# A change to a kernel

A Trainium2 kernel in raw Bass. Each change is traced through the code before it is run; then its result is given, and at the end why.

## The inputs

From the reference program:

~~~python
kernel_name = 'mk_decoder_postln_d1_seqx_r8_f287f1'
~~~

The reference program's inputs, by name, type and shape:

~~~text
x: float32 [32, 64, 128]
ctx_1024: float32 [32, 64, 128]
L0_attn_wq_sem: float32 [128, 64]
L0_attn_wk_sem: float32 [128, 64]
L0_attn_wq_geo: float32 [128, 64]
L0_attn_wk_geo: float32 [128, 64]
L0_attn_wv: float32 [128, 128]
L0_attn_wo: float32 [128, 128]
L0_attn_k_sem_null: float32 [64]
L0_attn_k_geo_null: float32 [64]
L0_attn_v_null: float32 [128]
L0_xattn_Wq: float32 [128, 128]
L0_xattn_bq: float32 [128]
L0_xattn_Wk: float32 [128, 128]
L0_xattn_bk: float32 [128]
L0_xattn_Wv: float32 [128, 128]
L0_xattn_bv: float32 [128]
L0_xattn_Wo: float32 [128, 128]
L0_xattn_bo: float32 [128]
L0_ffn_W1: float32 [8, 128, 512]
L0_ffn_b1: float32 [8, 512]
L0_ffn_W2: float32 [8, 512, 128]
L0_ffn_b2: float32 [8, 128]
L0_ffn_Wr: float32 [128, 8]
L0_ffn_br: float32 [8]
~~~

## The kernel

This version passes the check below. Parts that the changes do not touch are left out, as marked.

~~~python
from contextlib import ExitStack
import numpy as np
import concourse.bass as bass
from concourse import mybir
ALU = mybir.AluOpType
ACT = mybir.ActivationFunctionType
AX = mybir.AxisListType
F32 = mybir.dt.float32
BF16 = mybir.dt.bfloat16
I32 = mybir.dt.int32
U32 = mybir.dt.uint32
P = 128
B, T, D = 32, 64, 128
H, HD = 16, 8
E, F = 8, 512
NT = B * T // P
BPT = P // T
EPS = 1e-5
STRIPS, HPS = 4, 4
FC = F // P
SLOTS = (NT * P + E * (P - 1)) // P
REGION = NT * P + P
ROW = D + 2
NO_TOKEN = 1 << 20
SCALE = 0.5
# ... lines 26 to 33 stand in the diff
for _n, _w in CONSTS:
    COL[_n] = (_at, _at + _w)
    _at += _w
NCONST = _at
FIRST_CONSTS = COL["chan8"][0]
class Tile:
    def __init__(self, c, i=None, U=1):
        self.c, self.i, self.U = c, i, U
        self.n = c if i is None else i * U + c
    def __add__(self, k):
        return Tile(self.c + k, self.i, self.U)
    def ring(self, size):
        return self.c % size
    def turn(self, size):
        return self.c // size if self.i is None else self.i * (self.U // size) + self.c // size
def run_steps(eng, step, total, U, tail):
    looped = (total - tail) // U
    with eng.Fori(0, looped) as i:
        for c in range(U):
            step(Tile(c, i, U), False)
    for n in range(looped * U, total):
        step(Tile(n), True)
def decoder_layer(nc, a, out):
    with ExitStack() as ctx:
        def sb(name, shape, dt=F32):
            return ctx.enter_context(nc.sbuf_tensor(name, shape, dt))
        def sem(name):
            return ctx.enter_context(nc.semaphore(name))
# ... lines 62 to 72 stand in the diff
        x_all, ctxT = sb("x_all", [P, NT, D]), sb("ctxT", [P, B * T])
        pad_row = sb("pad_row", [P, ROW])
        token_ids = sb("token_ids", [P, NT], I32)
        def const(name, parts=P):
            lo, hi = COL[name]
# ... lines 78 to 93 stand in the diff
        stats2 = sb("stats2", [P, NT, 6])
        var_eps, rstd = sb("var_eps", [P, 2, NT]), sb("rstd", [P, 2, NT])
        sumT, sqk = sb("sumT", [P, 2, B]), sb("sqk", [P, 3, B])
# ... lines 97 to 114 left out
        gxT, hid, gel, gelT = sb("gxT", [P, 2, P]), sb("hid", [P, 2, F]), sb("gel", [P, 2, F]), sb("gelT", [P, 2, F])
        z, z_stats, z_mv, z_rstd = sb("z", [P, 2, D]), sb("z_stats", [P, 2, 6]), sb("z_mv", [P, 2, 2]), sb("z_rstd", [P, 2, 2])
        z_out = sb("z_out", [P, RING, D])
# ... lines 118 to 126 stand in the diff
            eps2_ready rstd2_ready x2_ready x2T_done x2T_ready logits_done lg_ready lmax_ready ld_ready lex_ready
            lsum_ready gate_ready eq_ready eqr_ready first_ready onehot_ready ranks_done counts_done slot1 slot2
            slot3 slots_ready cnt_ready row_at_ready empties_in route scattered scattered_last ef_ready e_ready
# ... lines 130 to 134 left out
        def count_first(eng, *values):
            values = [v if isinstance(v, int) else eng.to_reg(v) for v in values]
            eng.wait_ge(S["consts_in"], 16)
            return values if len(values) > 1 else values[0]
# ... lines 139 to 146 left out
        def circulants(engine, g):
            shape = [P, 4, 16, 8]
            engine.tensor_tensor(circ[:, 4 * g:4 * g + 4, :].rearrange("p t (a r) -> p t a r", r=8),
                                 const("band").rearrange("p (a r) -> p a r", r=8).unsqueeze(1).to_broadcast(shape),
                                 w_perm[:, :].rearrange("p (t r) -> p t r", r=8)[:, 4 * g:4 * g + 4, :].unsqueeze(2).to_broadcast(shape),
                                 ALU.mult).then_inc(S["circ_ready" if g == 0 else "circ_rest_ready"], 1)
        def add_empties(eng, experts_here):
            eng.wait_ge(S["cnt_ready"], 1)
# ... lines 155 to 169 stand in the diff
        def _(sp):
            def load_x(t):
                if t.i is not None or t.c >= 4:
                    sp.wait_ge(S["v_done"], t.n - 3)
                sp.dma_start(xT[:, t.ring(4), :], a["xT"][:, bass.ds(t.n * P, P)]).then_inc(x_in[t.ring(4)], 16)
            sp.dma_start(wqk[:, :], a["wqk"]).then_inc(S["wqk_in"], 16)
            load_x(Tile(0))
            sp.dma_start(consts[:, 0:FIRST_CONSTS], a["consts"][:, 0:FIRST_CONSTS]).then_inc(S["consts_in"], 16)
# ... lines 178 to 184 stand in the diff
            sp.dma_start(xattn_w[:, :, :], a["xattn_w"]).then_inc(S["weights_in"], 16)
            sp.dma_start(bo_bc[:, :], a["bo"].partition_broadcast(P)).then_inc(S["weights_in"], 16)
            sp.dma_start(ctxT[:, :], a["ctxT"]).then_inc(S["ctxT_in"], 16)
            sp.dma_start(x_all[:, :, :], a["x"].rearrange("(t p) d -> p t d", p=P)).then_inc(S["x_all_in"], 16)
            sp.dma_start(consts[:, FIRST_CONSTS:], a["consts"][:, FIRST_CONSTS:]).then_inc(S["late_consts_in"], 16)
            sp.dma_start(wr[:, :], a["wr"]).then_inc(S["router_in"], 16)
            sp.dma_start(br_bc[:, :], a["br"].partition_broadcast(P)).then_inc(S["router_in"], 16)
            sp.dma_start(token_ids[:, :], a["token_ids"]).then_inc(S["ids_in"], 16)
            sp.dma_start(pad_row[:, :], a["pad_row"].partition_broadcast(P)).then_inc(S["pad_row_in"], 16)
            sp.wait_ge(S["pad_row_in"], 16)
            sp.dma_start(rows_dram[E * REGION:, :], pad_row[:, :]).then_inc(S["empties_in"], 16)
# ... lines 196 to 198 left out
            sp.dma_start(w1[:, :], a["w1"]).then_inc(S["ffn_in"], 16)
            sp.dma_start(w2[:, :], a["w2"]).then_inc(S["ffn_in"], 16)
            sp.dma_start(b1_bc[:, :], a["b1"].partition_broadcast(P)).then_inc(S["ffn_in"], 16)
            sp.dma_start(b2_bc[:, :], a["b2"].partition_broadcast(P)).then_inc(S["ffn_in"], 16)
            def load_rows(t, static, row=None):
                r = t.ring(RING)
                row = sp.value_load(row_at[0:1, bass.ds(t.n, 1)], min_val=0, max_val=E * REGION) if row is None else row
                if not static or t.c >= RING:
                    sp.wait_ge(S["token_taken"], t.n - (RING - 1))
                sp.dma_start(g_rows[:, r, :], rows_dram[bass.ds(row, P), :]).then_inc(gathered[r], 16)
            add_empties(sp, range(E // 2))
            sp.wait_ge(S["row_at_ready"], 1)
            first_rows = [sp.value_load(row_at[0:1, n:n + 1], min_val=0, max_val=E * REGION) for n in range(RING)]
            sp.wait_ge(S["empties_in"], 16 * (E + 1))
            sp.wait_ge(S["scattered"], 16 * (NT - 4))
            sp.wait_ge(S["scattered_last"], 16 * 4)
# ... lines 215 to 217 left out
            with sp.Fori(0, n0) as i:
                for c in range(RING, 2 * RING):
                    load_rows(Tile(c, i, RING), False)
            for n in range(RING + RING * n0, SLOTS):
                load_rows(Tile(n), True)
# ... lines 223 to 268 stand in the diff
            for g in range(GROUPS):
                inverse_std(0, mv, g, "agg_ready", "eps_ready", "rstd_ready")
            pool.wait_ge(S["wperm_ready"], 1)
            circulants(nc.gpsimd, 1)
            pool.wait_ge(S["wperm_ready"], 2)
            circulants(nc.gpsimd, 2)
            circulants(nc.gpsimd, 3)
            for g in range(GROUPS - 1):
                inverse_std(1, mv2, g, "agg2_ready", "eps2_ready", "rstd2_ready")
            for g in range(GROUPS):
                if g == 1:
                    inverse_std(1, mv2, GROUPS - 1, "agg2_ready", "eps2_ready", "rstd2_ready")
                pool.wait_ge(S["slots_ready"], g + 1)
                pool.wait_ge(S["gate_ready"], g + 1)
                for t in range(4 * g, 4 * g + 4):
                    pool.indirect_dma_start(out=rows_dram, out_offset=bass.IndirectOffsetOnAxis(ap=slots[:, t:t + 1], axis=0),
                                            in_=rows[:, t, :], in_offset=None, bounds_check=E * REGION - 1,
                                            oob_is_err=False).then_inc(S["scattered" if g < GROUPS - 1 else "scattered_last"], 16)
            def deviation(t):
                r = t.ring(2)
                turn = count_first(pool, t.n + 1)
                pool.wait_ge(S["z_agg"], turn)
                nc.gpsimd.tensor_scalar(z_rstd[:, r, 0:1], z_mv[:, r, 1:2], EPS, None, ALU.add).then_inc(S["z_eps"], 1)
                pool.wait_ge(S["z_eps"], t.n + 1)
                nc.gpsimd.tensor_tensor(z_rstd[:, r, 1:2], z_rstd[:, r, 0:1], const("minus_half")[:, 0:1], ALU.pow).then_inc(S["z_rs"], 1)
            def store(t):
                q = t.ring(RING)
                turn = count_first(pool, t.n + 1)
                pool.wait_ge(S["z_ready"], turn)
# ... lines 298 to 304 left out
            run_steps(pool, finish_tile, SLOTS - 1, RING, 0)
            store(Tile(SLOTS - 1))
            for r in range(RING):
                pool.wait_ge(stored[r], 16 * ((SLOTS - 1 - r) // RING + 1))
        @block.tensor
# ... lines 310 to 317 stand in the diff
                pe.wait_ge(S["rope_done"], t.n + 1)
                if t.i is not None or t.c >= 1:
                    pe.wait_ge(S["v_ready"], t.n)
                nc.tensor.transpose(qkT_ps[:, 0:128], roped[:, r, 0:128], ident)
                nc.tensor.transpose(qkT_ps[:, 128:256], roped[:, r, 128:256], ident)
                for b in range(BPT):
                    for half in range(2):
# ... lines 325 to 376 stand in the diff
                nc.tensor.matmul(ps[:, 6, 0:128], xattn_w[:, 2, :], xattn_w[:, 3, :], start=True, stop=True)
                pe.wait_ge(S["bv_ready"], 1)
                nc.tensor.matmul(ps[:, 6, 128:256], bv_bc[:, :], xattn_w[:, 3, :], start=True, stop=True).then_inc(S["bvo_done"], 1)
            def context(g):
                bank = 6 if g == 1 else 4 + g
                if g == 0:
                    pe.wait_ge(S["ctxT_in"], 16)
                    pe.wait_ge(S["wvo_ready"], 1)
                    pe.wait_ge(S["bvo_ready"], 1)
                nc.tensor.matmul(ps[:, bank, :], ident, bvo[:, :].unsqueeze(1).to_broadcast([P, 4, P]), start=True, stop=False, skip_group_check=True)
                for c in range(4):
                    t = 4 * g + c
                    last = nc.tensor.matmul(ps[:, bank, c * P:(c + 1) * P], ctxT[:, t * P:(t + 1) * P], wvo[:, :],
                                            start=False, stop=True, skip_group_check=True)
                last.then_inc(S["cw_done"], 1)
# ... lines 392 to 394 left out
            pe.wait_ge(S["attn_in"], 16 * 4)
            turn_qk(Tile(0))
# ... lines 397 to 426 stand in the diff
                attn_step(Tile(n), True)
                if n == 0:
                    context(1)
                    pe.wait_ge(S["cw_ready"], 2)
            with pe.Fori(0, (NT - 8) // 4) as i:
                for c in range(4, 8):
                    attn_step(Tile(c, i, 4), False)
            for n in range(NT - 4, NT):
                attn_step(Tile(n), True)
            def sums(g):
                for t in range(4 * g, 4 * g + 4):
                    pe.wait_ge(S["x1_ready"], t + 1)
                    last = nc.tensor.matmul(ps[:, 0, BPT * t:BPT * (t + 1)], y_all[:, t, :], const("batch_ind"), start=True, stop=True)
                last.then_inc(S["sums_ready"], 1)
# ... lines 441 to 452 stand in the diff
            nc.tensor.matmul(ps[:, 2, 0:B], xattn_w[:, 1, :], sumT[:, 0, :], start=True, stop=True)
            nc.tensor.matmul(ps[:, 2, B:2 * B], xattn_w[:, 0, :], sumT[:, 1, :], start=True, stop=True).then_inc(S["sqk_done"], 1)
            pe.wait_ge(S["prod_ready"], 1)
            nc.tensor.matmul(ps[0:B, 3, 0:8], sqk[:, 2, :], const("chan8"), start=True, stop=True).then_inc(S["mean_done"], 1)
            pe.wait_ge(S["wt_ready"], 1)
            nc.tensor.matmul(ps[:, 3, 128:256], const("batch_rows", B), w_tiles[:, :], start=True, stop=True).then_inc(S["wtok_done"], 1)
            context(2)
            for g in range(GROUPS):
# ... lines 461 to 467 left out
                for c in range(4):
                    t = 4 * g + c
                    last = nc.tensor.matmul(ps[:, 4 + g, c * P:(c + 1) * P], circ[:, t, :], cw[:, t, :], start=True, stop=True)
                last.then_inc(S["mix_done"], 1)
            def turn_x2(g):
                for c in range(4):
                    pe.wait_ge(S["x2_ready"], 4 * g + c + 1)
                    last = nc.tensor.transpose(ps[:, 4 + g, c * P:(c + 1) * P], rows[:, 4 * g + c, 0:D], ident)
                last.then_inc(S["x2T_done"], 1)
            def router(g):
                pe.wait_ge(S["x2T_ready"], g + 1)
                for c in range(4):
                    last = nc.tensor.matmul(ps[:, g, c * E:(c + 1) * E], x2T[:, 4 * g + c, :], wr[:, :], start=True, stop=True)
                last.then_inc(S["logits_done"], 1)
            def ranks(g):
# ... lines 483 to 485 left out
                last = nc.tensor.matmul(ranks_ps, tri_b, oh, start=True, stop=False, skip_group_check=True)
                for s in range(1, 4):
                    last = nc.tensor.matmul(ranks_ps[:, E * s:], ones_b, oh[:, 0:E * (4 - s)], start=False, stop=True, skip_group_check=True)
                for t in range(4 * g):
                    last = nc.tensor.matmul(ranks_ps, ones_b, onehot[:, t:t + 1, :].to_broadcast([P, 4, E]),
                                            start=False, stop=True, skip_group_check=True)
                last.then_inc(S["ranks_done"], 1)
# ... lines 493 to 504 left out
            for t in range(NT):
                last = nc.tensor.matmul(ps[:, 0, 0:E], ones_b, onehot[:, t, :], start=(t == 0), stop=(t == NT - 1))
# ... lines 507 to 523 left out
            def turn_hidden(t):
                r = t.ring(2)
                pe.wait_ge(S["gel_ready"], t.n + 1)
                for c in range(FC):
                    last = nc.tensor.transpose(ps[:, 2 + r, c * P:(c + 1) * P], gel[:, r, c * P:(c + 1) * P], ident)
                last.then_inc(S["gelT_done"], 1)
            def down(t, static):
# ... lines 531 to 535 left out
                for c in range(FC):
                    last = nc.tensor.matmul(y_ps(r), gelT[:, r, c * P:(c + 1) * P], w2[:, bass.ds(e * (FC * D) + c * D, D)],
                                            start=(c == 0), stop=(c == FC - 1))
                last.then_inc(S["down_done"], 1)
# ... lines 540 to 567 left out
        def _(act):
            def copy(o, i):
# ... lines 570 to 579 stand in the diff
            def take_qv(t):
                r = t.ring(2)
                act.wait_ge(S["v_done"], t.n + 1)
                copy(qkT[:, r, :], qkT_ps).then_inc(S["qkT_ready"], 1)
                for half in range(2):
                    rows_h = slice(64 * half, 64 * half + 64)
                    dst = v_blocks[rows_h, t.ring(4), :].rearrange("p (g w) -> p g w", w=PAIR)
                    src = v_ps[rows_h, :].rearrange("p (g w) -> p g w", w=2 * HD)
                    last = copy(dst[:, :, half * (HD + 1):half * (HD + 1) + HD], src[:, :, half * HD:half * HD + HD])
                last.then_inc(S["v_ready"], 1)
            def exponent(t, half):
                cols_h = slice(512 * half, 512 * half + 512 + H * half)
                act.wait_ge(used[half], t.n + 1)
                nc.scalar.activation(probs[:, t.ring(2), cols_h], probs[:, t.ring(2), cols_h], ACT.Exp, scale=SCALE).then_inc(exped[half], 1)
            act.wait_ge(S["blocks_zero"], 1)
            def take_group(target, g, bank, done, ready):
                act.wait_ge(S[done], g + 1)
                copy(target[:, 4 * g:4 * g + 4, :].rearrange("p a b -> p (a b)"), ps[:, bank, :]).then_inc(S[ready], 1)
# ... lines 598 to 603 left out
            def attn_step(t, static):
                if not static or t.c >= 2:
                    take_attnT(t + -2)
                take_probsT(t, 0)
                if not static or t.c + 1 < NT:
                    exponent(t + 1, 0)
                take_probsT(t, 1)
                if not static or t.c + 3 < NT:
                    take_qv(t + 3)
                if not static or t.c + 1 < NT:
                    exponent(t + 1, 1)
# ... lines 615 to 645 left out
            def take_rows(t):
                act.wait_ge(S["gxT_done"], t.n + 1)
                copy(gxT[:, t.ring(2), :], ps[:, 4 + t.ring(2), 0:P]).then_inc(S["gxT_ready"], 1)
# ... lines 649 to 652 left out
            def take_hidden(t):
                r = t.ring(2)
                act.wait_ge(S["gelT_done"], t.n + 1)
                copy(gelT[:, r, :], ps[:, 2 + r, :]).then_inc(S["gelT_ready"], 1)
# ... lines 657 to 668 left out
        def _(dve):
# ... lines 670 to 675 left out
            def rope(t):
                r = t.ring(2)
                dve.wait_ge(S["proj_done"], t.n + 1)
                main = proj_ps[:, 0:256].rearrange("p (h c) -> p h c", c=HD)
                ra = roped[:, r, :].rearrange("p (h c) -> p h c", c=HD)
                rb = rope_b[:, r, :].rearrange("p (h c) -> p h c", c=4)
                v.tensor_tensor(ra, main, const("cos8").unsqueeze(1).to_broadcast([P, 2 * H, HD]), ALU.mult)
                for a in (0, 2):
# ... lines 684 to 709 stand in the diff
                                rden[:, r, :].unsqueeze(2).to_broadcast([P, H, HD]), ALU.mult).then_inc(S["attn_ready"], 1)
            def residual(t):
                y = y_all[:, bass.ds(t.n, 1), :].squeeze(1)
                dve.wait_ge(S["wo_done"], t.n + 1)
                v.tensor_tensor(y, wo_ps, x_all[:, bass.ds(t.n, 1), :].squeeze(1), ALU.add).then_inc(S["wo_used"], 1)
            def statistics(t):
                turn = count_first(dve, t.n + 1)
                dve.wait_ge(S["wo_used"], turn)
                v.bn_stats(stats[:, bass.ds(t.n, 1), :].squeeze(1), y_all[:, bass.ds(t.n, 1), :].squeeze(1)).then_inc(S["y_all_ready"], 1)
            v.memset(v_blocks[:, :, :], 0.0).then_inc(S["blocks_clear"], 1)
            dve.wait_ge(S["blocks_clear"], 1)
            for half in range(2):
                ones_at = v_blocks[64 * half:64 * half + 64, :, :].rearrange("p r (g w) -> p (r g) w", w=PAIR)[:, :, half * (HD + 1) + HD]
                last = v.memset(ones_at, 1.0)
            last.then_inc(S["blocks_zero"], 1)
# ... lines 725 to 753 stand in the diff
            v.tensor_copy(tri_b, const("earlier"))
# ... lines 755 to 772 stand in the diff
                for c in range(4, 8):
                    attn_step(Tile(c, i, 4), False)
# ... lines 775 to 778 left out
            def normalized(k, mean_var, source, target, t, done):
                v.tensor_scalar(target, source[:, t, :], mean_var[:, t, 0:1], rstd[:, k, t:t + 1],
                                ALU.subtract, ALU.mult).then_inc(S[done], 1)
            def first_norm(g):
                dve.wait_ge(S["rstd_ready"], g + 1)
                for t in range(4 * g, 4 * g + 4):
                    normalized(0, mv, y_all, y_all[:, t, :], t, "x1_ready")
            for n in range(NT - 4, NT):
                attn_step(Tile(n), True)
                if n < NT - 1:
# ... lines 789 to 796 stand in the diff
                statistics(Tile(n))
            aggregate(stats, mv, GROUPS - 1, "y_all_ready", "agg_ready")
            first_norm(GROUPS - 1)
            dve.wait_ge(S["sums_ready"], GROUPS)
            v.tensor_copy(sumT[:, 1, :], ps[:, 0, 0:B]).then_inc(S["sumT_ready"], 1)
            v.tensor_scalar(cols[:, 1:3], cols[:, 1:3], float(T), None, ALU.mult).then_inc(S["sk_ready"], 1)
            dve.wait_ge(S["sqk_done"], 1)
            dve.wait_ge(S["sk_ready"], 1)
            v.tensor_scalar(sqk[:, 0, :], ps[:, 2, 0:B], cols[:, 2:3], 1.0 / (H * T), ALU.add, ALU.mult).then_inc(S["sq_ready"], 1)
            dve.wait_ge(S["sq_ready"], 1)
            v.scalar_tensor_tensor(sqk[:, 2, :], ps[:, 2, B:2 * B], cols[:, 1:2], sqk[:, 0, :], ALU.add, ALU.mult).then_inc(S["prod_ready"], 1)
            dve.wait_ge(S["mean_done"], 1)
            mean = ps[0:B, 3, 0:8]
            v.tensor_reduce(wcol[:, 0:1], mean, AX.X, ALU.max).then_inc(S["m_max"], 1)
            dve.wait_ge(S["m_max"], 1)
            v.tensor_scalar(wsm[:, 0, :], mean, wcol[:, 0:1], None, ALU.subtract).then_inc(S["m_sub"], 1)
            dve.wait_ge(S["m_exp"], 1)
            v.tensor_reduce(wcol[:, 1:2], wsm[:, 1, :], AX.X, ALU.add).then_inc(S["m_sum"], 1)
# ... lines 815 to 817 left out
            v.tensor_scalar(wsm[:, 2, :], wsm[:, 1, :], wcol[:, 2:3], None, ALU.mult).then_inc(S["w_ready"], 1)
            dve.wait_ge(S["w_ready"], 1)
            v.tensor_tensor(w_tiles[:, :].rearrange("p (t c) -> p t c", c=8), const("batch_tile", B).rearrange("p (t c) -> p t c", c=8),
                            wsm[:, 2, :].unsqueeze(1).to_broadcast([B, NT, 8]), ALU.mult).then_inc(S["wt_ready"], 1)
# ... lines 822 to 824 left out
            def permute(half):
# ... lines 826 to 828 left out
                v.tensor_tensor(taps, w_tok[:, :].rearrange("p (t c) -> p t c", c=8)[:, tiles, :].unsqueeze(2).to_broadcast([P, n, 8, 8]),
                                const("tap_of").rearrange("p (r c) -> p r c", c=8).unsqueeze(1).to_broadcast([P, n, 8, 8]),
                                ALU.mult).then_inc(S["wtaps"], 1)
                dve.wait_ge(S["wtaps"], half + 1)
                v.tensor_reduce(w_perm[:, :].rearrange("p (t r) -> p t r", r=8)[:, tiles, :], taps, AX.X, ALU.add).then_inc(S["wperm_ready"], 1)
# ... lines 834 to 955 left out
            def z_statistics(t, static):
                r = t.ring(2)
                turn = count_first(dve, t.n + 1)
# ... lines 959 to 962 left out
                turn = count_first(dve, t.n + 1)
                dve.wait_ge(S["z_st"], turn)
# ... lines 965 to 984 left out
def shape_constants():
# ... lines 986 to 997 left out
    c["batch_tile"] = (p[:, None] // BPT == p[None] // 8)
    c["tap_of"] = ((p[:, None, None] - np.arange(8)[None, :, None]) % 8 == np.arange(8)[None, None]).reshape(P, 64)
    c["band"] = (p[:, None] // T == p[None] // T) & ((p[:, None] - p[None]) % T < 8)
    c["batch_ind"] = (p[:, None] // T == np.arange(BPT)[None])
    c["rev8"] = np.broadcast_to(8 - np.arange(8)[None], (P, 8))
    c["thresholds"] = np.broadcast_to(P * np.arange(16)[None], (P, 16))
# ... lines 1004 to 1010 stand in the diff
    c["earlier"] = p[:, None] < p[None]
    f32 = np.concatenate([c[n].astype(np.float32) for n, _ in CONSTS], 1)
    ids = (P * np.arange(NT)[None] + p[:, None]).astype(np.int32)
    pad = np.zeros(ROW, np.int32)
    pad[D + 1] = NO_TOKEN
    return f32, ids, pad.view(np.float32)
def kernel(**inputs):
# ... lines 1018 to 1021 left out
    L = "L0_attn_"
    def headed(geo, sem):
        return np.concatenate([geo.reshape(-1, H, 4), sem.reshape(-1, H, 4)], 2).reshape(-1, P)
# ... lines 1025 to 1027 left out
    knull = headed(g[L + "k_geo_null"][None], g[L + "k_sem_null"][None])[0]
    arrays = {
        "consts": f32, "token_ids": ids, "pad_row": pad,
        "x": x, "xT": x.T, "ctxT": g["ctx_1024"].reshape(B * T, D).T,
        "wqk": np.concatenate([headed(g[L + "wq_geo"], g[L + "wq_sem"]), headed(g[L + "wk_geo"], g[L + "wk_sem"])], 1),
# ... lines 1033 to 1047 left out
~~~

## The check

Each version is built for the chip and then run in the instruction-level simulator with its race detector on. The run must end, and the outputs must be finite and agree with the reference within bounds. A version can fail by a data race, a semaphore race, a deadlock, NaN or inf, wrong values, a read of memory that it has not written, or a refusal by the build. The simulator fills memory that was never written with NaN and refuses most reads of bytes that still belong to an earlier tile.

## Change 1, to the kernel above

~~~diff
--- before.py
+++ after.py
@@ -26,8 +26,9 @@
 RING = 6
 GROUPS = NT // 4
 PAIR = 2 * (HD + 1)
+KW = T + 1
 CONSTS = [("ident", 128), ("cos8", 8), ("sin4", 4), ("strip", 4), ("strip_head", 4), ("head16", 16), ("causal", T),
-          ("same_pos", T), ("chan8", 8), ("batch_rows", 128), ("batch_tile", 128), ("tap_of", 64),
+          ("chan8", 8), ("batch_rows", 128), ("batch_tile", 128), ("tap_of", 64),
           ("band", 128), ("batch_ind", 2), ("rev8", 8), ("thresholds", 16), ("upto8", 64), ("region_at", E), ("slot_row", SLOTS),
           ("slot_j", SLOTS), ("minus_half", 16), ("earlier", P)]
 COL, _at = {}, 0
@@ -62,11 +63,11 @@
         rows_dram = nc.dram_tensor("token_rows", (E * REGION + P, ROW), F32, kind="Internal").ap()
         ps = ctx.enter_context(nc.psum_tensor("ps", [P, 8, 512], F32))
         consts = sb("consts", [P, NCONST])
-        cb = sb("cb", [P, 2 * P], BF16)
+        cb = sb("cb", [P, 3 * P + KW], BF16)
         wqk, wv, wo = sb("wqk", [P, 256]), sb("wv", [P, P]), sb("wo", [P, P])
         xattn_w = sb("xattn_w", [P, 4, P])
         cols = sb("cols", [P, 4])
-        vnull_bc, bo_bc = sb("vnull_bc", [16, P]), sb("bo_bc", [P, P])
+        vnull_bc, bo_bc = sb("vnull_bc", [P, P]), sb("bo_bc", [P, P])
         wr, br_bc = sb("wr", [P, E]), sb("br_bc", [P, E])
         w1, w2 = sb("w1", [P, E * F]), sb("w2", [P, E * FC * D])
         b1_bc, b2_bc = sb("b1_bc", [P, E * F]), sb("b2_bc", [P, E * D])
@@ -78,16 +79,17 @@
             return consts[0:parts, lo:hi]
         ident = const("ident")
         tri_b, ones_b = cb[:, 0:P], cb[:, P:2 * P]
-        knull, vnull = sb("knull", [P, H]), sb("vnull", [H, H * (HD + 1)])
+        ident_b, causal_b = cb[:, 2 * P:3 * P], cb[:, 3 * P:3 * P + KW]
+        vnull = sb("vnull", [P, H * (HD + 1)])
         bv_bc, wvo, bvo = sb("bv_bc", [P, P]), sb("wvo", [P, P]), sb("bvo", [P, P])
         xT = sb("xT", [P, 4, P])
         roped, rope_b = sb("roped", [P, 2, 256]), sb("rope_b", [P, 2, 128])
-        qkT, q_strips, k4 = sb("qkT", [P, 2, 2 * P]), sb("q_strips", [P, 2, STRIPS, P]), sb("k4", [P, 2, 2, BPT, HPS, T])
+        qkT, k4 = sb("qkT", [P, 2, 2 * P]), sb("k4", [P, 2, BPT, HPS, KW])
         v_blocks = sb("v_blocks", [P, 4, BPT * 8 * PAIR])
-        null_s = sb("null_s", [P, 2, H])
-        row_max, row_max2 = sb("row_max", [P, 2, H]), sb("row_max2", [P, 2, H])
+        row_max = sb("row_max", [P, 2, H])
         probs = sb("probs", [P, 2, H * T + H])
-        probsT, nullT = sb("probsT", [P, 2, 8, P]), sb("nullT", [16, 2, P])
+        probsT = sb("probsT", [P, 2, 8, P])
+        null_v, weighed = sb("null_v", [P, 2, H * (HD + 1)]), sb("weighed", [P, 2, H * (HD + 1)])
         rden, attn, attnT = sb("rden", [P, 2, H]), sb("attn", [P, 2, P]), sb("attnT", [P, 2, P])
         y_all, y2_all = sb("y_all", [P, NT, D]), sb("y2_all", [P, NT, D])
         stats, mv, mv2 = sb("stats", [P, NT, 6]), sb("mv", [P, NT, 2]), sb("mv2", [P, NT, 2])
@@ -118,9 +120,8 @@
         S = {name: sem(name) for name in """
             wqk_in consts_in late_consts_in router_in weights_in attn_in x_in0 x_in1 x_in2 x_in3 x_all_in ctxT_in
             ffn_in ids_in pad_row_in mask_ready blocks_clear blocks_zero knull_ready vnull_ready bv_ready
-            wvo_ready bvo_done bvo_ready proj_done rope_b_done rope_done v_done qkT_ready null_taken k4_ready
-            v_ready null_done exp0 exp1 scored0 scored1 used0 used1 max_a0 max_a1 max0 max1 probsT_done0
-            probsT_done1 probsT_ready attn_done attn_r attn_ready attnT_done attnT_ready wo_done wo_used
+            wvo_ready bvo_done bvo_ready proj_done rope_b_done rope_done v_done qkT_ready k4_ready
+            v_ready exp0 exp1 scored used0 used1 max_ready probsT_done probsT_ready null_v_ready attn_done attn_w attn_r attn_ready attnT_done attnT_ready wo_done wo_used
             y_all_ready agg_ready eps_ready rstd_ready x1_ready sums_ready sumT_ready sqk_done sk_ready sq_ready
             prod_ready mean_done m_max m_sub m_exp m_sum m_rec w_ready wt_ready wtok_done wtok_ready wtaps
             wperm_ready cw_done cw_ready circ_ready circ_rest_ready mix_done y2_ready y2_stats agg2_ready
@@ -155,15 +156,13 @@
             for e in experts_here:
                 count = eng.value_load(cnt_i[0:1, e:e + 1], min_val=0, max_val=NT * P)
                 eng.dma_start(rows_dram[bass.ds(count + e * REGION, P), :], pad_row[:, :]).then_inc(S["empties_in"], 16)
-        scored, used, max_a, maxed, exped = ([S[f"{k}{half}"] for half in range(2)] for k in ("scored", "used", "max_a", "max", "exp"))
-        probsT_done = [S["probsT_done0"], S["probsT_done1"]]
+        used, exped = ([S[f"{k}{half}"] for half in range(2)] for k in ("used", "exp"))
         gathered = [S[f"gathered{r}"] for r in range(RING)]
         stored = [S[f"out_st{r}"] for r in range(RING)]
-        scores_ps = [ps[:, half, :].rearrange("p (h k) -> p h k", k=T) for half in range(2)]
-        nullT_ps, wo_ps = ps[0:16, 2, 0:P], ps[:, 2, 128:256]
-        probsT_ps = [ps[:, 4 + half, :] for half in range(2)]
+        strips_ps = ps[:, 0:STRIPS, 0:HPS * KW].rearrange("p s (h k) -> p s h k", k=KW)
+        probsT_ps = ps[:, 4, :]
+        proj_ps, wo_ps = ps[:, 5, 0:256], ps[:, 5, 256:384]
         attn_ps, attnT_ps = ps[:, 6, 0:H * (HD + 1)], ps[:, 6, 256:384]
-        proj_ps, null_ps = ps[:, 3, 0:256], ps[:, 3, 256:256 + H]
         qkT_ps, v_ps = ps[:, 7, 0:256], ps[:, 7, 256:512]
         block = ctx.enter_context(nc.Block())
         @block.sync
@@ -178,7 +177,7 @@
             sp.dma_start(wv[:, :], a["wv"]).then_inc(S["attn_in"], 16)
             load_x(Tile(1))
             sp.dma_start(cols[:, :], a["cols"]).then_inc(S["attn_in"], 16)
-            sp.dma_start(vnull_bc[:, :], a["v_null"].partition_broadcast(16)).then_inc(S["attn_in"], 16)
+            sp.dma_start(vnull_bc[:, :], a["v_null"].partition_broadcast(P)).then_inc(S["attn_in"], 16)
             load_x(Tile(2))
             sp.dma_start(wo[:, :], a["wo"]).then_inc(S["attn_in"], 16)
             load_x(Tile(3))
@@ -223,46 +222,56 @@
         @block.gpsimd
         def _(pool):
             def rope_add(t):
-                turn, blocks = count_first(pool, t.n + 1, t.n * 4)
+                turn, blocks = count_first(pool, t.n + 1, t.n)
                 pool.wait_ge(S["rope_b_done"], turn)
                 if t.i is not None or t.c >= 2:
                     pool.wait_ge(S["k4_ready"], blocks)
                 r = t.ring(2)
                 ra = roped[:, r, :].rearrange("p (h c) -> p h c", c=HD)[:, :, 0:4]
                 nc.gpsimd.tensor_tensor(ra, ra, rope_b[:, r, :].rearrange("p (h c) -> p h c", c=4), ALU.add).then_inc(S["rope_done"], 1)
-            def qk_blocks(t):
+            def k_blocks(t):
                 turn = count_first(pool, t.n + 1)
                 pool.wait_ge(S["qkT_ready"], turn)
-                pool.wait_ge(S["rope_done"], 2 if t.i is None and t.c == 0 else turn)
-                r = t.ring(2)
-                for half in range(2):
-                    rows_h = slice(64 * half, 64 * half + 64)
-                    strips = slice(2 * half, 2 * half + 2)
-                    nc.gpsimd.tensor_tensor(q_strips[rows_h, r, strips, :], qkT[rows_h, r, 0:P].unsqueeze(1).to_broadcast([64, 2, P]),
-                                            const("strip")[rows_h, strips].unsqueeze(2).to_broadcast([64, 2, P]), ALU.mult).then_inc(S["k4_ready"], 1)
-                    src = qkT[rows_h, r, P:2 * P].rearrange("p (b k) -> p b k", b=BPT).unsqueeze(2).to_broadcast([64, BPT, HPS, T])
-                    m = const("strip_head")[rows_h, :].unsqueeze(1).unsqueeze(3).to_broadcast([64, BPT, HPS, T])
-                    nc.gpsimd.tensor_tensor(k4[rows_h, r, half, :, :, :], src, m, ALU.mult).then_inc(S["k4_ready"], 1)
+                r = t.ring(2)
+                src = qkT[:, r, P:2 * P].rearrange("p (b k) -> p b k", b=BPT).unsqueeze(2).to_broadcast([P, BPT, HPS, T])
+                m = const("strip_head").unsqueeze(1).unsqueeze(3).to_broadcast([P, BPT, HPS, T])
+                nc.gpsimd.tensor_tensor(k4[:, r, :, :, 0:T], src, m, ALU.mult).then_inc(S["k4_ready"], 1)
+            def null_values(t):
+                turn, before = count_first(pool, t.n + 1, t.n + -1 if t.i is not None or t.c >= 2 else 0)
+                pool.wait_ge(exped[1], turn)
+                if t.i is not None or t.c >= 2:
+                    pool.wait_ge(S["attn_w"], before)
+                r = t.ring(2)
+                weights = probs[:, r, H * T:H * T + H].unsqueeze(2).to_broadcast([P, H, HD + 1])
+                nc.gpsimd.tensor_tensor(null_v[:, r, :].rearrange("p (h w) -> p h w", w=HD + 1), weights,
+                                        vnull[:, :].rearrange("p (h w) -> p h w", w=HD + 1), ALU.mult).then_inc(S["null_v_ready"], 1)
             rope_add(Tile(0))
             rope_add(Tile(1))
-            pool.wait_ge(S["mask_ready"], 1)
-            qk_blocks(Tile(0))
-            qk_blocks(Tile(1))
+            k_blocks(Tile(0))
+            k_blocks(Tile(1))
             rope_add(Tile(2))
-            qk_blocks(Tile(2))
+            k_blocks(Tile(2))
             rope_add(Tile(3))
+            pool.wait_ge(S["vnull_ready"], 1)
             def attn_step(t, static):
-                qk_blocks(t + 3)
+                null_values(t)
+                if not static or t.c + 3 < NT:
+                    k_blocks(t + 3)
                 if not static or t.c + 4 < NT:
                     rope_add(t + 4)
-            run_steps(pool, attn_step, NT - 3, 4, 1)
+            for n in range(4):
+                attn_step(Tile(n), True)
+            with pool.Fori(0, (NT - 8) // 4) as i:
+                for c in range(4, 8):
+                    attn_step(Tile(c, i, 4), False)
+            for n in range(NT - 4, NT):
+                attn_step(Tile(n), True)
             def inverse_std(k, mean_var, g, ready, eps_done, done):
                 tiles = slice(4 * g, 4 * g + 4)
                 pool.wait_ge(S[ready], 4 * g + 4)
                 nc.gpsimd.tensor_scalar(var_eps[:, k, tiles], mean_var[:, tiles, 1], EPS, None, ALU.add).then_inc(S[eps_done], 1)
                 pool.wait_ge(S[eps_done], g + 1)
                 nc.gpsimd.tensor_tensor(rstd[:, k, tiles], var_eps[:, k, tiles], const("minus_half")[:, tiles], ALU.pow).then_inc(S[done], 1)
-            pool.wait_ge(S["k4_ready"], 4 * NT)
             pool.wait_ge(S["ids_in"], 16)
             nc.gpsimd.tensor_copy(rows[:, :, D + 1:D + 2].bitcast(I32).squeeze(2), token_ids[:, :])
             pool.wait_ge(S["late_consts_in"], 16)
@@ -310,8 +319,8 @@
         def _(pe):
             def project(t):
                 pe.wait_ge(x_in[t.ring(4)], (t.turn(4) + 1) * 16)
-                if t.i is not None or t.c >= 2:
-                    pe.wait_ge(S["null_taken"], 1 if t.i is None and t.c == 2 else t.n - 2)
+                if t.i is not None or t.c >= 1:
+                    pe.wait_ge(S["rope_b_done"], t.n)
                 nc.tensor.matmul(proj_ps, xT[:, t.ring(4), :], wqk[:, :], start=True, stop=True).then_inc(S["proj_done"], 1)
             def turn_qk(t):
                 r = t.ring(2)
@@ -325,52 +334,50 @@
                         last = nc.tensor.matmul(v_ps[64 * half:64 * half + 64, b * P:(b + 1) * P], xT[:, t.ring(4), b * T:(b + 1) * T],
                                                 wv[:, :], start=True, stop=True)
                 last.then_inc(S["v_done"], 1)
-            def scores(t, half):
-                r = t.ring(2)
-                if half == 0:
-                    pe.wait_ge(S["k4_ready"], (t + 1).n * 4)
+            def scores(t):
+                r = t.ring(2)
                 if t.i is not None or t.c >= 1:
-                    pe.wait_ge(used[half], t.n)
-                for s in range(2):
+                    pe.wait_ge(used[0], t.n)
+                    pe.wait_ge(used[1], t.n)
+                for s in range(STRIPS):
+                    nc.tensor.matmul(ps[:, s, 0:HPS * KW], ident_b, causal_b.unsqueeze(1).to_broadcast([P, HPS, KW]),
+                                     start=True, stop=False, skip_group_check=True)
+                pe.wait_ge(S["k4_ready"], (t + 1).n)
+                for s in range(STRIPS):
+                    rows_s = slice(32 * s, 32 * s + 32)
                     for b in range(BPT):
-                        last = nc.tensor.matmul(ps[b * T:(b + 1) * T, half, 256 * s:256 * s + 256],
-                                                q_strips[:, r, 2 * half + s, b * T:(b + 1) * T],
-                                                k4[:, r, half, b, :, :], start=True, stop=True)
-                last.then_inc(scored[half], 1)
-                if half == 0:
-                    pe.wait_ge(S["rope_b_done"], t.n + 3 if t.i is not None else 2 if t.c == 0 else min(t.c + 3, NT))
-                    nc.tensor.matmul(null_ps, qkT[:, r, 0:P], knull[:, :], start=True, stop=True).then_inc(S["null_done"], 1)
+                        last = nc.tensor.matmul(ps[b * T:(b + 1) * T, s, 0:HPS * KW], qkT[rows_s, r, b * T:(b + 1) * T],
+                                                k4[rows_s, r, b, :, :].rearrange("p h k -> p (h k)"),
+                                                start=False, stop=True, skip_group_check=True)
+                last.then_inc(S["scored"], 1)
             def turn_probs(t, half):
                 r = t.ring(2)
                 pe.wait_ge(exped[half], t.n + 1)
-                if half == 0 and (t.i is not None or t.c >= 1):
-                    pe.wait_ge(S["probsT_ready"], t.n)
+                if half == 1 or t.i is not None or t.c >= 1:
+                    pe.wait_ge(S["probsT_ready"], t.n * 2 + half)
                 for c in range(4 * half, 4 * half + 4):
-                    last = nc.tensor.transpose(probsT_ps[half][:, (c % 4) * P:(c % 4 + 1) * P], probs[:, r, c * P:(c + 1) * P], ident)
-                if half == 1:
-                    if t.i is not None or t.c >= 3:
-                        pe.wait_ge(S["wo_used"], t.n - 2)
-                    last = nc.tensor.transpose(nullT_ps, probs[:, r, H * T:H * T + H], ident)
-                last.then_inc(probsT_done[half], 1)
+                    last = nc.tensor.transpose(probsT_ps[:, (c % 4) * P:(c % 4 + 1) * P], probs[:, r, c * P:(c + 1) * P], ident)
+                last.then_inc(S["probsT_done"], 1)
             def mix_values(t):
                 r = t.ring(2)
-                pe.wait_ge(S["probsT_ready"], t.n + 1)
+                pe.wait_ge(S["probsT_ready"], t.n * 2 + 2)
                 pe.wait_ge(S["v_ready"], t.n + 1)
                 if t.i is not None or t.c >= 1:
                     pe.wait_ge(S["attnT_ready"], t.n)
-                nc.tensor.matmul(attn_ps, nullT[:, r, :], vnull[:, :], start=True, stop=False, skip_group_check=True)
                 for c in range(8):
                     for b in range(BPT):
                         at = PAIR * (8 * b + c)
                         last = nc.tensor.matmul(ps[b * T:(b + 1) * T, 6, PAIR * c:PAIR * (c + 1)], probsT[:, r, c, b * T:(b + 1) * T],
-                                                v_blocks[:, t.ring(4), at:at + PAIR], start=False, stop=True, skip_group_check=True)
+                                                v_blocks[:, t.ring(4), at:at + PAIR], start=True, stop=True)
                 last.then_inc(S["attn_done"], 1)
             def turn_attn(t):
                 pe.wait_ge(S["attn_ready"], t.n + 1)
                 nc.tensor.transpose(attnT_ps, attn[:, t.ring(2), :], ident).then_inc(S["attnT_done"], 1)
-            def project_out(t, read):
+            def project_out(t):
                 pe.wait_ge(S["attnT_ready"], t.n + 1)
-                pe.wait_ge(S["probsT_ready"], read.n + 1)
+                if t.i is not None or t.c >= 1:
+                    pe.wait_ge(S["wo_used"], t.n)
+                pe.wait_ge(S["rope_b_done"], (t + 6).n if t.i is not None else min(t.c + 6, NT))
                 nc.tensor.matmul(wo_ps, attnT[:, t.ring(2), :], wo[:, :], start=True, stop=True).then_inc(S["wo_done"], 1)
             def context_weights():
                 pe.wait_ge(S["weights_in"], 32)
@@ -397,30 +404,27 @@
             project(Tile(1))
             context_weights()
             turn_qk(Tile(1))
+            pe.wait_ge(S["mask_ready"], 1)
             pe.wait_ge(S["knull_ready"], 1)
-            scores(Tile(0), 0)
-            scores(Tile(0), 1)
+            scores(Tile(0))
             project(Tile(2))
             context(0)
             turn_qk(Tile(2))
             project(Tile(3))
-            pe.wait_ge(S["vnull_ready"], 1)
             pe.wait_ge(S["cw_ready"], 1)
             def attn_step(t, static):
-                if not static or t.c + 1 < NT:
-                    scores(t + 1, 0)
                 if not static or t.c >= 2:
                     turn_attn(t + -2)
                 turn_probs(t, 0)
                 if not static or t.c + 1 < NT:
-                    scores(t + 1, 1)
+                    scores(t + 1)
                 turn_probs(t, 1)
                 if not static or t.c >= 1:
                     mix_values(t + -1)
                 if not static or t.c + 3 < NT:
                     turn_qk(t + 3)
                 if not static or t.c >= 2:
-                    project_out(t + -2, t)
+                    project_out(t + -2)
                 if not static or t.c + 4 < NT:
                     project(t + 4)
             for n in range(4):
@@ -441,12 +445,10 @@
             pe.wait_ge(S["late_consts_in"], 16)
             turn_attn(Tile(NT - 2))
             mix_values(Tile(NT - 1))
-            pe.wait_ge(S["wo_used"], NT - 2)
-            project_out(Tile(NT - 2), Tile(NT - 1))
+            project_out(Tile(NT - 2))
             sums(0)
             turn_attn(Tile(NT - 1))
-            pe.wait_ge(S["wo_used"], NT - 1)
-            project_out(Tile(NT - 1), Tile(NT - 1))
+            project_out(Tile(NT - 1))
             for g in range(1, GROUPS):
                 sums(g)
             pe.wait_ge(S["sumT_ready"], 1)
@@ -570,10 +572,8 @@
                 return nc.scalar.activation(o, i, ACT.Copy)
             def take_probsT(t, half):
                 r = t.ring(2)
-                act.wait_ge(probsT_done[half], t.n + 1)
-                last = copy(probsT[:, r, 4 * half:4 * half + 4, :].rearrange("p a b -> p (a b)"), probsT_ps[half])
-                if half == 1:
-                    copy(nullT[:, r, :], nullT_ps).then_inc(S["probsT_ready"], 1)
+                act.wait_ge(S["probsT_done"], t.n * 2 + 1 + half)
+                copy(probsT[:, r, 4 * half:4 * half + 4, :].rearrange("p a b -> p (a b)"), probsT_ps).then_inc(S["probsT_ready"], 1)
             def take_attnT(t):
                 act.wait_ge(S["attnT_done"], t.n + 1)
                 copy(attnT[:, t.ring(2), :], attnT_ps).then_inc(S["attnT_ready"], 1)
@@ -684,26 +684,26 @@
                     last = v.tensor_tensor(rb[:, :, a:a + 2], main[:, :, 2 - a:4 - a],
                                            const("sin4")[:, a:a + 2].unsqueeze(1).to_broadcast([P, 2 * H, 2]), ALU.mult)
                 last.then_inc(S["rope_b_done"], 1)
-            def take_null(t):
-                dve.wait_ge(S["null_done"], t.n + 1)
-                v.tensor_copy(null_s[:, t.ring(2), :], null_ps).then_inc(S["null_taken"], 1)
-            def subtract_max(t, half):
-                r = t.ring(2)
-                heads = slice(8 * half, 8 * half + 8)
-                dve.wait_ge(scored[half], t.n + 1)
-                v.tensor_reduce(row_max[:, r, heads], scores_ps[half], AX.X, ALU.max).then_inc(max_a[half], 1)
-                dve.wait_ge(max_a[half], t.n + 1)
-                dve.wait_ge(S["null_taken"], t.n + 1)
-                v.tensor_tensor(row_max2[:, r, heads], row_max[:, r, heads], null_s[:, r, heads], ALU.max).then_inc(maxed[half], 1)
-                dve.wait_ge(maxed[half], t.n + 1)
-                if half == 1:
-                    v.tensor_tensor(probs[:, r, H * T:H * T + H], null_s[:, r, :], row_max2[:, r, :], ALU.subtract)
-                v.tensor_tensor(probs[:, r, 512 * half:512 * half + 512].rearrange("p (h k) -> p h k", k=T), scores_ps[half],
-                                row_max2[:, r, heads].unsqueeze(2).to_broadcast([P, 8, T]), ALU.subtract).then_inc(used[half], 1)
+            def subtract_max(t):
+                r = t.ring(2)
+                dve.wait_ge(S["scored"], t.n + 1)
+                v.tensor_reduce(row_max[:, r, :].rearrange("p (s h) -> p s h", h=HPS), strips_ps, AX.X, ALU.max).then_inc(S["max_ready"], 1)
+                dve.wait_ge(S["max_ready"], t.n + 1)
+                for half in range(2):
+                    if half == 1:
+                        v.tensor_tensor(probs[:, r, H * T:H * T + H].rearrange("p (s h) -> p s h", h=HPS), strips_ps[:, :, :, T],
+                                        row_max[:, r, :].rearrange("p (s h) -> p s h", h=HPS), ALU.subtract)
+                    top = row_max[:, r, 8 * half:8 * half + 8].rearrange("p (s h) -> p s h", h=HPS)
+                    v.tensor_tensor(probs[:, r, 512 * half:512 * half + 512].rearrange("p (s h k) -> p s h k", h=HPS, k=T),
+                                    strips_ps[:, 2 * half:2 * half + 2, :, 0:T], top.unsqueeze(3).to_broadcast([P, 2, HPS, T]),
+                                    ALU.subtract).then_inc(used[half], 1)
             def normalize(t):
                 r = t.ring(2)
-                heads = attn_ps.rearrange("p (h w) -> p h w", w=HD + 1)
+                heads = weighed[:, r, :].rearrange("p (h w) -> p h w", w=HD + 1)
                 dve.wait_ge(S["attn_done"], t.n + 1)
+                dve.wait_ge(S["null_v_ready"], t.n + 1)
+                v.tensor_tensor(weighed[:, r, :], attn_ps, null_v[:, r, :], ALU.add).then_inc(S["attn_w"], 1)
+                dve.wait_ge(S["attn_w"], t.n + 1)
                 v.reciprocal(rden[:, r, :], heads[:, :, HD]).then_inc(S["attn_r"], 1)
                 dve.wait_ge(S["attn_r"], t.n + 1)
                 v.tensor_tensor(attn[:, r, :].rearrange("p (h w) -> p h w", w=HD), heads[:, :, 0:HD],
@@ -725,29 +725,24 @@
             dve.wait_ge(S["consts_in"], 16)
             dve.wait_ge(S["wqk_in"], 16)
             rope(Tile(0))
-            for half in range(2):
-                other = slice(64 - 64 * half, 128 - 64 * half)
-                v.tensor_copy(k4[other, :, half, :, :, :].rearrange("p r b h k -> p r (b h) k"),
-                              const("causal")[other, :].unsqueeze(1).unsqueeze(1).to_broadcast([64, 2, BPT * HPS, T]))
-                last = v.tensor_copy(q_strips[other, :, 2 * half:2 * half + 2, :].rearrange("p r s (b k) -> p r (s b) k", k=T),
-                                     const("same_pos")[other, :].unsqueeze(1).unsqueeze(1).to_broadcast([64, 2, 2 * BPT, T]))
-            last.then_inc(S["mask_ready"], 1)
+            v.tensor_copy(ident_b, ident)
+            v.memset(causal_b[:, T:KW], 0.0)
+            v.tensor_copy(causal_b[:, 0:T], const("causal")).then_inc(S["mask_ready"], 1)
             rope(Tile(1))
             dve.wait_ge(S["attn_in"], 64)
-            v.tensor_scalar(knull[:, :], const("head16"), cols[:, 0:1], None, ALU.mult).then_inc(S["knull_ready"], 1)
+            v.tensor_scalar(k4[:, :, :, :, T].rearrange("p r b h -> p (r b) h"), const("strip_head").unsqueeze(1).to_broadcast([P, 2 * BPT, HPS]),
+                            cols[:, 0:1], None, ALU.mult).then_inc(S["knull_ready"], 1)
             vnull_h = vnull[:, :].rearrange("p (h w) -> p h w", w=HD + 1)
-            v.tensor_tensor(vnull_h[:, :, 0:HD], ident[0:H, 0:H].unsqueeze(2).to_broadcast([H, H, HD]),
-                            vnull_bc[:, :].rearrange("p (h w) -> p h w", w=HD), ALU.mult)
-            v.tensor_copy(vnull_h[:, :, HD], ident[0:H, 0:H]).then_inc(S["vnull_ready"], 1)
+            v.memset(vnull_h[:, :, HD], 1.0)
+            v.tensor_copy(vnull_h[:, :, 0:HD], vnull_bc[:, :].rearrange("p (h w) -> p h w", w=HD)).then_inc(S["vnull_ready"], 1)
             v.tensor_scalar(bv_bc[:, :], ident, 0.0, cols[:, 3:4], ALU.mult, ALU.add).then_inc(S["bv_ready"], 1)
             dve.wait_ge(S["weights_in"], 32)
             dve.wait_ge(S["bvo_done"], 1)
             v.tensor_copy(wvo[:, :], ps[:, 6, 0:128]).then_inc(S["wvo_ready"], 1)
             v.tensor_tensor(bvo[:, :], ps[:, 6, 128:256], bo_bc[:, :], ALU.add).then_inc(S["bvo_ready"], 1)
-            take_null(Tile(0))
-            subtract_max(Tile(0), 0)
-            subtract_max(Tile(0), 1)
+            subtract_max(Tile(0))
             rope(Tile(2))
+            rope(Tile(3))
             dve.wait_ge(S["ctxT_in"], 16)
             v.tensor_reduce(sumT[:, 0, :], ctxT[:, :].rearrange("p (b k) -> p b k", k=T), AX.X, ALU.add)
             dve.wait_ge(S["late_consts_in"], 16)
@@ -755,18 +750,15 @@
             v.memset(ones_b, 1.0)
             dve.wait_ge(S["x_all_in"], 16)
             def attn_step(t, static):
-                if not static or t.c + 3 < NT:
-                    rope(t + 3)
-                if not static or t.c >= 3:
-                    residual(t + -3)
                 if not static or t.c + 1 < NT:
-                    take_null(t + 1)
-                    subtract_max(t + 1, 0)
-                    subtract_max(t + 1, 1)
-                if not static or t.c >= 3:
-                    statistics(t + -3)
+                    subtract_max(t + 1)
                 if not static or t.c >= 1:
                     normalize(t + -1)
+                if not static or t.c + 4 < NT:
+                    rope(t + 4)
+                if not static or t.c >= 2:
+                    residual(t + -2)
+                    statistics(t + -2)
             for n in range(4):
                 attn_step(Tile(n), True)
             with dve.Fori(0, (NT - 8) // 4) as i:
@@ -789,8 +781,6 @@
                     aggregate(stats, mv, n - (NT - 4), "y_all_ready", "agg_ready")
                 if n >= NT - 3:
                     first_norm(n - (NT - 3))
-            residual(Tile(NT - 3))
-            statistics(Tile(NT - 3))
             normalize(Tile(NT - 1))
             for n in (NT - 2, NT - 1):
                 residual(Tile(n))
@@ -1004,7 +994,6 @@
     c["region_at"] = np.broadcast_to(REGION * np.arange(E)[None], (P, E))
     c["slot_row"] = np.broadcast_to(P * np.arange(SLOTS)[None], (P, SLOTS))
     c["upto8"] = np.broadcast_to((np.arange(8)[None] <= np.arange(8)[:, None]).reshape(1, 64), (P, 64))
-    c["same_pos"] = p[:, None] % T == np.arange(T)[None]
     c["slot_j"] = np.broadcast_to(np.arange(SLOTS)[None], (P, SLOTS))
     c["minus_half"] = np.full((P, 16), -0.5)
     c["causal"] = np.where(np.arange(T)[None] <= (p % T)[:, None], 0.0, -1e30)
~~~

### Trace

1. Hunks in order.
- Constants: `KW = 65`; `same_pos` goes.
- Buffers: `cb` grows to hold `ident_b` and `causal_b`; `vnull` spans P partitions; `k4` becomes [P,2,BPT,HPS,KW]; `q_strips`, `nullT`, `null_s`, `row_max2` go; `null_v` and `weighed` arrive.
- Semaphores: `scored`, `max_ready`, `probsT_done` become single; `null_v_ready` and `attn_w` are new.
- PSUM: scores in banks 0-3, probsT in bank 4, proj and wo in bank 5.
- SP: `v_null` broadcast to P.
- Pool: `k_blocks`, `null_values`, new step order.
- PE: mask matmul plus row-strip scores; one bank for probsT; no null transpose; `project_out` waits changed.
- ACT: `take_probsT` counts.
- DVE: mask, null key and value setup, `subtract_max`, `normalize`, new step order.

2. Does the scores group accumulate properly? The mask matmul has `start=True` over all 128 partitions and columns 0:260 of bank s, so those bits are set. The strip matmuls then use `start=False` on partitions b*64..+63 and the same columns, so they add. Each strip s reads rows 32s..32s+31 and writes its own bank s, so two strips never share a bank. The skill's PSUM page states that separate row tiles may not share a bank at one time. That is kept between strips.

3. Are the new operands written first? `ident_b` and `causal_b` come before `mask_ready`, `k4[..., T]` before `knull_ready`, and PE waits on both before `scores(Tile(0))`. `vnull` precedes `vnull_ready`, which Pool waits on. `cols` is covered by `attn_in` 64. The subtractions have one PSUM input each. Space shrinks: `q_strips` alone frees 4096 bytes, while `null_v` and `weighed` add 2304 together.

4. Bank 5 is shared by proj and wo. PE step t runs `project_out(t-2)`, then `project(t+4)`. Could `project(t+4)` collide with DVE's read in `residual(t-2)`? DVE step t runs `rope(t+4)` before `residual(t-2)`, and `rope(t+4)` waits `proj_done` t+5, so that write has finished. `project_out(t-1)` next waits `wo_used` t-1 and `rope_b_done` t+5, so both DVE readers have finished. At t = 2: `project_out(0)` waits `rope_b_done` 6, which is `rope(5)` in DVE step 1. In the last steps the wait is `min(..., NT)`. Bank 5 is ordered.

5. Bank 4: `turn_probs(t, half)` waits `probsT_ready` 2t+half, and ACT waits `probsT_done` 2t+1+half. For t = 0: half 0 has no wait, half 1 waits 1, ACT waits 1 then 2. `context(0)` used bank 4 earlier, and `cw_ready` 1 is waited before the steps. This alternates correctly.

6. `qkT` and `k4` reuse. `take_qv(t+3)` overwrites the slot of t+1 after `v_done` t+4; `turn_qk(t+3)` is issued after `scores(t+1)`, and matmuls complete in program order. `scores(t+1)` itself waited `k4_ready` t+2, so Pool's read of that slot is over. `k_blocks(t+3)` follows `qkT_ready` t+4, hence follows the same scores.

7. `null_v` reuse: `null_values(t)` waits `attn_w` >= t-1, which is `normalize(t-2)`'s add. For t = 2 the wait is 1, from tile 0. Closed by `pool.wait_ge(S["attn_w"], before)`.

8. `probs` is also a ring of two, and Pool is now a reader. In the previous code the null columns were read by PE's `nc.tensor.transpose(nullT_ps, probs[:, r, H * T:H * T + H], ident)`, ahead of later scores on PE's own queue. Now `weights = probs[:, r, H * T:H * T + H]` is read on Pool. What holds `subtract_max(t+2)`, which writes the same columns, until `null_values(t)` has read them?

9. Hand run at t = 0.
- Pool's prologue ends with `k_blocks(2)`, `rope_add(3)` and the `vnull_ready` wait; then comes `null_values(0)`, reading `probs[:, 0, 1024:1040]`.
- DVE step 0: `subtract_max(1)`, no normalize, `rope(4)`. DVE step 1 starts with `subtract_max(2)`, writing `probs[:, 0, 1024:1040]`; `normalize(0)`, with its `null_v_ready` 1 wait, comes after it.
- `subtract_max(2)` waits `scored` 3. `scores(Tile(2))`, in PE step 1, waits `used` 2 on both halves and `k4_ready` 3. The third `k4_ready` comes from `k_blocks(2)`, in the prologue before `null_values(0)`.
- Earlier on PE: `turn_qk(3)` in step 0 waits `rope_done` 4, from `rope_add(3)`, again before `null_values(0)`. `project(4)` waits only `rope_b_done`, from DVE. `turn_probs(1, 0)` waits ACT.
- `turn_qk(4)`, which needs `rope_add(4)` and would prove `null_values(0)` finished, is issued after `scores(Tile(2))` in PE step 1.

10. The middle trip. `scores(t+2)` in PE step t+1 waits `k4_ready` t+3, from `k_blocks(t+2)` in Pool step t-1. `turn_attn(t-1)` there implies `normalize(t-1)`, hence only `null_values(t-1)`. The last Pool instruction known finished is `rope_add(t+3)`, immediately before `null_values(t)`. ACT's printed waits name PE and DVE semaphores. ACT lines 615-645 and some DVE lines are left out; being unchanged, they cannot name the new `null_v_ready`. The order therefore falls short by one tile, on every trip through NT-4.

11. Could Pool's wait on `exped[1]` supply the order? It makes the read follow tile t's exponent, not precede the next write. It bounds the wrong side. The exponent of t+2 also rewrites these columns in place, behind the same unprotected write.

12. Is there a deadlock that comes first? PE step t needs ACT `take_probsT(t,0)` before `turn_probs(t,1)`; ACT's next `exponent(t+1,0)` needs `scores(t+1)`, already issued. DVE's `rope(t+4)` needs `project(t+4)`, which needs `rope(t+3)` from step t-1. Pool step t needs `exped[1]` t+1 and `qkT_ready` t+4, neither depending on a later Pool step. No cycle appears.

13. Values: strip s, head h is head 4s+h in `row_max`, `probs` and `vnull`; the maximum includes column T with mask 0; the weight sum gains the null weight through the ones column. `mix_values` uses single `start=True` writes, which clear bits and leave data. The arithmetic agrees.

14. Weighing: one fault is found, the unordered Pool read of `probs` null columns in `null_values(t)` against DVE's write in `subtract_max(t+2)`. The read normally runs well before the write, so values would probably be right, but no semaphore chain proves it. The forecast is a data race reported on `probs`, first between `null_values(0)` and `subtract_max(2)`. The remaining doubt is a detector that judges only actual overlap, or an unseen wait.

Verdict before the run: it fails with a data race (chance of passing: 12 in 100).

### Result

The version failed with a data race.

~~~text
RaceCondition: Single-core race (core 0)
WRITE(probs) without proper synchronization with prior op READ(probs) which is Pool instruction #13, but this WRITE is only synchronized with Pool instructions through #12.
Prior Instruction I-523 :  PL TensorTensor wait:S[exp1]>=1 out=[dt.float32@null_v_set:[[288, 128], [1, 144]]] in=[dt.float32@probs_set+1024:[[2080, 128], [1, 16], [0, 9]], dt.float32@vnull_set:[[144, 128], [1, 144]]] op=AluOpType.mult  update:S[null_v_ready]++1
Current Instruction I-3007 : DVE TensorTensor out=[dt.float32@probs_set+1024:[[2080, 128], [1, 16]]] in=[dt.float32@ps_set+64:[[4096, 128], [512, 4], [65, 4]], dt.float32@row_max_set:[[32, 128], [1, 16]]] op=AluOpType.subtract 
~~~

## Trying a fix

Steps 8 to 10 found it: Pool's read I-523, waiting `exp1` at 1, is `null_values(0)`; DVE's write I-3007 is the null-column subtraction of `subtract_max(2)`, proved only through Pool #12. The cure is a DVE wait there for `null_v_ready`, counting through two tiles earlier.

~~~diff
--- before.py
+++ after.py
@@ -692,4 +692,6 @@
                 for half in range(2):
                     if half == 1:
+                        if t.i is not None or t.c >= 2:
+                            dve.wait_ge(S["null_v_ready"], (t + -1).n)
                         v.tensor_tensor(probs[:, r, H * T:H * T + H].rearrange("p (s h) -> p s h", h=HPS), strips_ps[:, :, :, T],
                                         row_max[:, r, :].rearrange("p (s h) -> p s h", h=HPS), ALU.subtract)
~~~

Tile t now waits for t-1 completions, the last from `null_values(t-2)`; t = 2 waits for 1. The later exponent inherits the order through `used[1]`. `normalize(t-2)`, next on DVE, already waits for the same count, and that Pool step needs only earlier DVE steps, so no cycle appears. No space is added. A second race, hidden by this one or resting on left-out lines, is the main doubt. Chance of passing: 84 in 100.

The patched version deadlocked.

~~~text
DeadlockException: Deadlock detected!
simulate(): machine quiescent with 23 timeline(s) still parked — deadlock:
  core 0 I-126: parked on SemWait { wait: SyncWait { sync_type: semaphore, id: 201, ant_name: Some("cnt_ready"), wait_mode: sem_ge_imm, wait_value: Some(1), wait_reg: None }, receive_overhead_ns: 0 }
  core 0 I-1657: parked on DeviceAcquire { device: Engine { engine: PE, component: WAIT_STAGE }, role: OTHER, parts: DeviceParts { mask: 65535, mode: 0 } }
  core 0 I-1657: parked on SemWait { wait: SyncWait { sync_type: semaphore, id: 143, ant_name: Some("attn_ready"), wait_mode: sem_ge_imm, wait_value: Some(14), wait_reg: None }, receive_overhead_ns: 29 }
  core 0 I-1659: parked on DeviceAcquire { device: Engine { engine: PE, component: WAIT_STAGE }, role: OTHER, parts: DeviceParts { mask: 65535, mode: 0 } }
[cut]
~~~

### A second try, on top of the first

The first try's cause held: the `probs` race is gone, and a deadlock it hid shows. The message is cut; the PE wait for `attn_ready` 14 is `turn_attn(Tile(13))`, needing `normalize(Tile(13))` in DVE step 14. After step 13, DVE runs `first_norm(0)`, waiting for `rstd_ready` 1. Pool supplies that only after its attention steps, which the change extended to `null_values(15)`. That waits for `exped[1]` 16, hence for `subtract_max(Tile(15))` in DVE step 14: a cycle. `cnt_ready` is downstream. The repair must put step 14 before the first such wait. Running the three norms after step 15 does so: `null_values(15)` then has the exponent and `attn_w` 14, supplied by step 14. This keeps Pool's steps whole; interleaving `inverse_std` there would be a larger patch.

~~~diff
--- before.py
+++ after.py
@@ -782,6 +782,7 @@
                 if n < NT - 1:
                     aggregate(stats, mv, n - (NT - 4), "y_all_ready", "agg_ready")
-                if n >= NT - 3:
-                    first_norm(n - (NT - 3))
+                if n == NT - 1:
+                    for g in range(GROUPS - 1):
+                        first_norm(g)
             normalize(Tile(NT - 1))
             for n in (NT - 2, NT - 1):
~~~

After DVE step 15 Pool can finish its steps and supply `rstd_ready` 3 from aggregates 0 to 2, already issued. PE's `sums(0)` needs these norms only after `project_out(14)`, whose `wo_used` 14 comes from step 15 itself; `normalize(15)` follows the norms without feeding them. Counts and their order stay the same. Doubt remains over the left-out tail lines and any later fault still hidden. Chance of passing: 85 in 100.

The patched version passed the check.

The pass confirms both hunks together; neither was shown sufficient alone, and the patched version was not run on a chip. Both faults are cured. "must put step 14 before the first such wait" is too strong: Pool could post `rstd_ready` 1 before `null_values(15)`. Moving `first_norm(1)`, already after step 14, was more than needed, and `first_norm(0)` needed only to follow step 14; both now follow step 15. Calling `cnt_ready` downstream leaned on left-out lines. The printed part of the deadlock message names no wait for `rstd_ready` or `exp1`: the cycle was read from the code, and the pass after moving only the norms bears it out.

## Why change 1 failed

The deciding rule is the skill's: engines run in parallel and order only through semaphores. A Pool instruction known to be finished says nothing of the next one on that queue. Before the change, the null columns were read by a PE transpose into `nullT_ps`, ahead of the later scores in PE order, so the wait on the scores covered that read too.

The second fault has its own rule: each engine takes its instructions in order, so a wait can be met only if what posts it does not itself need work placed after that wait. In the old order Pool's attention steps ended at tile NT-1's `qk_blocks` and needed no work of DVE's step 14 or later, so `inverse_std` could run while DVE stood at `first_norm(0)`. The new `null_values` put a need for later DVE work in front of it.

A chip could be harmed by the race: a late Pool would weigh the null value with tile t + 2's data.

The trace in hindsight. The forecast was right. Steps 8 to 10 decided it: step 8 found the new Pool reader of the two-slot `probs`, step 9 traced `scored` 3 back to `k4_ready` 3 and `rope_done` 4, and step 10 showed the order short by one tile.

Step 12 is false: there is a cycle in the last steps, which the first try's run showed once the race was gone. The step followed the regular trips and did not carry the order into the tail, where `first_norm(0)` stands between DVE's steps and `inverse_std` after all of Pool's. Step 14's single fault is therefore one too few. Step 9 is also loose: `project(4)` waits `x_in` as well as `rope_b_done`, which does not change its result. Recounted: 4096 and 2304 bytes, `rope_b_done` 6 for `project_out(0)`, `used` 2 and `k4_ready` 3 for `scores(Tile(2))`.

Step 10 rested in part on left-out lines, inferred from their being unchanged. The result settles step 14's doubt about an unseen wait and about a detector that judges only actual overlap: it reported the missing order.

To carry over. When a change moves the read of a ring buffer to another engine, trace the next writer of that slot back through its waits, and check that one of them follows the new reader's completion rather than an earlier instruction on that engine. Then trace the new reader's own waits through the last steps, where other work stands between them.
